# A change to a kernel

A Trainium2 kernel in raw Bass. Each change is traced through the code before it is run; then its result is given, and at the end why.

## The kernel

This version passes the check below.

~~~python
from contextlib import ExitStack
import numpy as np
import concourse.bass as bass
from concourse import mybir
P = 128
F = 32
S = 512
HALF = F // 2
N_SMALL = 8
N_GATHER = F - N_SMALL
GROUP = 16
CHUNKS = GROUP * N_GATHER // P
N_GROUPS = S // GROUP
RING = 18
BATCH = 64
GPB = BATCH // GROUP
N_BATCH = S // BATCH
QUADS = BATCH // 4
BLOCK = 128
N_BLOCK = S // BLOCK
KT = 4
T_SLOTS = 3
SHIFT = [(r + HALF) % F for r in range(F)]
ALU = mybir.AluOpType
ACT = mybir.ActivationFunctionType
F32 = mybir.dt.float32
F16 = mybir.dt.float16
BF16 = mybir.dt.bfloat16
I32 = mybir.dt.int32
U16 = mybir.dt.uint16
U8 = mybir.dt.uint8
def small_features(rows):
    return sorted(sorted(range(F), key=lambda f: (rows[f], f))[:N_SMALL])
def build(nc, rows, table, gather_ids, gather_base, small_ids, row_ids, low_mask, dense_mask,
          dense, identity, w1, b1, w2, b2, w3, out):
    small = small_features(rows)
    first_row = [sum(rows[:f]) for f in range(F)]
    H1 = w1.shape[2]
    H2 = w2.shape[2]
    M1, M2 = H1 // P, H2 // P
    RPP = row_ids.shape[1]
    small_parts = [rows[f] // RPP for f in small]
    with ExitStack() as ctx:
        def sb(name, shape, dt=F32):
            return ctx.enter_context(nc.sbuf_tensor(name, shape, dt))
        def psum(name, shape):
            return ctx.enter_context(nc.psum_tensor(name, shape, F32))
        def sem(name):
            return ctx.enter_context(nc.semaphore(name))
        ident = sb("ident", [P, P])
        raw_ids = sb("raw_ids", [P, N_GROUPS * CHUNKS], I32)
        base_ids = sb("base_ids", [P, N_GROUPS * CHUNKS], I32)
        row_of = sb("row_of", [P, N_GROUPS * CHUNKS], I32)
        rows_in = sb("rows_in", [P, RING, CHUNKS, P])
        small_bc = sb("small_bc", [P, N_SMALL, S], I32)
        small_half = sb("small_half", [P, 2, S], F16)
        row_num = sb("row_num", [P, RPP])
        tab = sb("tab", [P, T_SLOTS, RPP, P])
        tab_top = tab[:].rearrange("p b r d -> p b (r d)").bitcast(BF16).rearrange(
            "p b (r d h) -> p b r d h", d=P, h=2)[:, :, :, :, 1]
        tab_byte = tab[:].rearrange("p b r d -> p b (r d)").bitcast(U8).rearrange(
            "p b (w y) -> p b w y", y=4)
        byte1 = sb("byte1", [P, 2, RPP * P], BF16)
        byte0 = sb("byte0", [P, 2, RPP * P], BF16)
        onehot = sb("onehot", [P, 2, RPP, S], BF16)
        et_padded = sb("et_padded", [P, HALF + S * F])
        et = et_padded[:, HALF:].rearrange("p (s f) -> p s f", f=F)
        et_top = et_padded[:, HALF:].bitcast(BF16).rearrange("p (s f h) -> p s f h", f=F, h=2)
        et_low = et_padded[:, HALF:].bitcast(U16).rearrange("p (s f h) -> p s f h", f=F, h=2)
        mask_low = sb("mask_low", [P, HALF], I32)
        mask_dense = sb("mask_dense", [P, KT], I32)
        dense_at = sb("dense_at", [P, KT, S])
        own = sb("own", [P, 2, QUADS, F])
        packed = sb("packed", [P, 2, QUADS, HALF])
        z = sb("z", [P, 2, KT, BLOCK])
        w1_sb = sb("w1_sb", [P, KT, H1])
        w2_sb = sb("w2_sb", [P, M1, H2])
        w3_sb = sb("w3_sb", [P, M2])
        b1_sb = sb("b1_sb", [P, M1])
        b2_sb = sb("b2_sb", [P, M2])
        h1 = sb("h1", [P, M1, BLOCK])
        h2 = sb("h2", [P, M2, BLOCK])
        y_sb = sb("y_sb", [1, S])
        turned = psum("turned", [P, 2, 512])
        dots = psum("dots", [P, QUADS, 4, F])
        h1_ps = psum("h1_ps", [P, M1, BLOCK])
        h2y_ps = psum("h2y_ps", [P, 4, BLOCK])
        picked = dots[:].rearrange("p (b h c) s f -> p b h (c s f)", b=2, h=2)
        ids_loaded = sem("ids_loaded")
        rows_known = sem("rows_known")
        small_loaded = [sem(f"small_loaded{i}") for i in range(2)]
        consts_loaded = sem("consts_loaded")
        weights_loaded = sem("weights_loaded")
        dense_zeroed = sem("dense_zeroed")
        dense_loaded = sem("dense_loaded")
        tab_loaded = [sem(f"tab_loaded{i}") for i in range(T_SLOTS)]
        gathered = [sem(f"gathered{i}") for i in range(RING)]
        small_halved = sem("small_halved")
        onehot_made = sem("onehot_made")
        small_picked = sem("small_picked")
        small_placed = sem("small_placed")
        transposed = sem("transposed")
        placed_dve = sem("placed_dve")
        placed_act = sem("placed_act")
        products_done = sem("products_done")
        bytes_dve = sem("bytes_dve")
        bytes_act = sem("bytes_act")
        own_copied = sem("own_copied")
        shifted = sem("shifted")
        packed_ready = sem("packed_ready")
        spread_act = sem("spread_act")
        spread_dve = sem("spread_dve")
        z_ready = sem("z_ready")
        l1_done = sem("l1_done")
        h1_ready = sem("h1_ready")
        l2_done = sem("l2_done")
        h2_ready = sem("h2_ready")
        l3_done = sem("l3_done")
        y_copied = sem("y_copied")
        out_stored = sem("out_stored")
        block = ctx.enter_context(nc.Block())
        @block.sync
        def _(sp):
            sp.dma_start(raw_ids[:], gather_ids).then_inc(ids_loaded, 16)
            sp.dma_start(base_ids[:], gather_base).then_inc(ids_loaded, 16)
            def load_table(i):
                r0 = first_row[small[i]]
                n = small_parts[i]
                sp.dma_start(tab[0:n, i % T_SLOTS],
                             table[r0:r0 + n * RPP, :].rearrange("(p r) d -> p r d", r=RPP)
                             ).then_inc(tab_loaded[i % T_SLOTS], 16)
            load_table(0)
            sp.dma_start(small_bc[:, 1:, :], small_ids[1:, :].partition_broadcast(P)
                         ).then_inc(small_loaded[1], 16)
            for i in range(1, T_SLOTS):
                load_table(i)
            sp.dma_start(ident[:], identity).then_inc(consts_loaded, 16)
            sp.dma_start(mask_low[:], low_mask).then_inc(consts_loaded, 16)
            sp.dma_start(mask_dense[:], dense_mask).then_inc(consts_loaded, 16)
            sp.wait_ge(dense_zeroed, 1)
            for a in range(HALF):
                row = 32 * (a // KT) + a
                sp.dma_start(dense_at[row:row + 1, a % KT, :], dense[a:a + 1, :]
                             ).then_inc(dense_loaded, 16)
            for i in range(T_SLOTS, N_SMALL):
                sp.wait_ge(small_picked, i - T_SLOTS + 1)
                load_table(i)
            for dst, src in ((w1_sb, w1), (w2_sb, w2), (w3_sb, w3), (b1_sb, b1), (b2_sb, b2)):
                sp.dma_start(dst[:], src).then_inc(weights_loaded, 16)
            sp.wait_ge(y_copied, N_BLOCK)
            sp.dma_start(out, y_sb[:]).then_inc(out_stored, 16)
            sp.wait_ge(out_stored, 16)
        @block.gpsimd
        def _(pool):
            pool.wait_ge(rows_known, 1)
            for g in range(N_GROUPS):
                if g >= RING:
                    pool.wait_ge(transposed, g - RING + 1)
                for c in range(CHUNKS):
                    n = g * CHUNKS + c
                    nc.gpsimd.indirect_dma_start(
                        out=rows_in[:, g % RING, c, :], out_offset=None, in_=table,
                        in_offset=bass.IndirectOffsetOnAxis(ap=row_of[:, n:n + 1], axis=0)
                    ).then_inc(gathered[g % RING], 16)
        def place_group(copy, g):
            return copy(et[:, g * GROUP:(g + 1) * GROUP, 0:N_GATHER],
                        turned[:, g % 2, 0:GROUP * N_GATHER].rearrange("p (s f) -> p s f", s=GROUP))
        def spread(copy, k, q, s):
            col = (k % 2) * BATCH + s * QUADS
            return copy(z[32 * q:32 * q + 32, (k // 2) % 2, :, col:col + QUADS],
                        packed[32 * s:32 * s + 32, k % 2, :, KT * q:KT * q + KT]
                        .rearrange("p c k -> p k c"))
        @block.tensor
        def _(pe):
            for i in range(N_SMALL):
                pe.wait_ge(tab_loaded[i % T_SLOTS], 16 * (i // T_SLOTS + 1))
                if i >= 2:
                    pe.wait_ge(small_placed, 2 * (i - 1))
                n = small_parts[i]
                for r in range(RPP):
                    pe.wait_ge(onehot_made, i * RPP + r + 1)
                    nc.tensor.matmul(picked[:, i % 2, 0, :], tab_top[0:n, i % T_SLOTS, r],
                                     onehot[0:n, i % 2, r, :],
                                     start=(r == 0), stop=(r == RPP - 1))
                pe.wait_ge(bytes_dve, i + 1)
                pe.wait_ge(bytes_act, i + 1)
                for r in range(RPP):
                    for byte in (byte1, byte0):
                        mm = nc.tensor.matmul(picked[:, i % 2, 1, :],
                                              byte[0:n, i % 2, r * P:(r + 1) * P],
                                              onehot[0:n, i % 2, r, :],
                                              start=(r == 0 and byte is byte1),
                                              stop=(r == RPP - 1 and byte is byte0))
                mm.then_inc(small_picked, 1)
            def transpose_batch(k):
                for g in range(k * GPB, (k + 1) * GPB):
                    if g == 0:
                        pe.wait_ge(consts_loaded, 48)
                    pe.wait_ge(gathered[g % RING], 16 * CHUNKS * (g // RING + 1))
                    if g >= 2:
                        pe.wait_ge((placed_dve, placed_act)[g % 2], g // 2)
                    for c in range(CHUNKS):
                        mm = nc.tensor.transpose(turned[:, g % 2, c * P:(c + 1) * P],
                                                 rows_in[:, g % RING, c, :], ident[:])
                    mm.then_inc(transposed, 1)
            def products(k):
                if k == 0:
                    pe.wait_ge(small_placed, 2 * N_SMALL)
                else:
                    pe.wait_ge(own_copied, 4 * k)
                for g in range(k * GPB, (k + 1) * GPB):
                    pe.wait_ge((placed_dve, placed_act)[g % 2], g // 2 + 1)
                    for c in range((g % GPB) * 4, (g % GPB) * 4 + 4):
                        s0 = k * BATCH + 4 * c
                        four = et_padded[:, HALF + s0 * F:HALF + (s0 + 4) * F]
                        mm = nc.tensor.matmul(dots[:, c], four, four, start=True, stop=True)
                mm.then_inc(products_done, 1)
            def layer1(b):
                if b == 0:
                    pe.wait_ge(weights_loaded, 16 * 5)
                pe.wait_ge(z_ready, 2 * (b + 1))
                if b >= 1:
                    pe.wait_ge(h1_ready, M1 * b)
                for m in range(M1):
                    for t in range(KT):
                        mm = nc.tensor.matmul(h1_ps[:, m, :], w1_sb[:, t, m * P:(m + 1) * P],
                                              z[:, b % 2, t, :], start=(t == 0), stop=(t == KT - 1))
                mm.then_inc(l1_done, 1)
            def layers23(b):
                pe.wait_ge(h1_ready, M1 * (b + 1))
                if b >= 1:
                    pe.wait_ge(y_copied, b)
                for m in range(M2):
                    for t in range(M1):
                        mm = nc.tensor.matmul(h2y_ps[:, m, :], w2_sb[:, t, m * P:(m + 1) * P],
                                              h1[:, t, :], start=(t == 0), stop=(t == M1 - 1))
                mm.then_inc(l2_done, 1)
                pe.wait_ge(h2_ready, M2 * (b + 1))
                for t in range(M2):
                    mm = nc.tensor.matmul(h2y_ps[0:1, M2, :], w3_sb[:, t:t + 1], h2[:, t, :],
                                          start=(t == 0), stop=(t == M2 - 1))
                mm.then_inc(l3_done, 1)
            for k in range(N_BATCH):
                transpose_batch(k)
                if k >= 2:
                    if k % 2 == 0:
                        layer1(k // 2 - 1)
                    else:
                        layers23(k // 2 - 1)
                products(k)
            layer1(N_BLOCK - 1)
            layers23(N_BLOCK - 1)
        @block.scalar
        def _(act):
            act.dma_start(small_bc[:, 0:1, :], small_ids[0:1, :].partition_broadcast(P)
                          ).then_inc(small_loaded[0], 16)
            act.dma_start(row_num[:], row_ids).then_inc(small_loaded[0], 16)
            def place_small(i):
                act.wait_ge(small_picked, i + 1)
                nc.scalar.copy(et_top[:, :, N_GATHER + i, 1], picked[:, i % 2, 0, :]
                               ).then_inc(small_placed, 1)
                nc.scalar.copy(et_low[:, :, N_GATHER + i, 0], picked[:, i % 2, 1, :]
                               ).then_inc(small_placed, 1)
            for i in range(N_SMALL):
                if i == 0:
                    act.wait_ge(small_loaded[0], 32)
                if i == 1:
                    act.wait_ge(small_loaded[1], 16)
                if i >= 2:
                    act.wait_ge(onehot_made, RPP * (i - 1))
                nc.scalar.copy(small_half[:, i % 2, :], small_bc[:, i, :]).then_inc(small_halved, 1)
                act.wait_ge(tab_loaded[i % T_SLOTS], 16 * (i // T_SLOTS + 1))
                if i >= 2:
                    act.wait_ge(small_picked, i - 1)
                nc.scalar.mul(byte1[0:small_parts[i], i % 2, :], tab_byte[0:small_parts[i], i % T_SLOTS, :, 1], 256.0
                              ).then_inc(bytes_act, 1)
                if i >= 1:
                    place_small(i - 1)
            place_small(N_SMALL - 1)
            def relu1(b):
                act.wait_ge(l1_done, b + 1)
                if b >= 1:
                    act.wait_ge(l2_done, b)
                if b == 0:
                    act.wait_ge(weights_loaded, 16 * 5)
                for m in range(M1):
                    nc.scalar.activation(h1[:, m, :], h1_ps[:, m, :], ACT.Relu,
                                         bias=b1_sb[:, m:m + 1]).then_inc(h1_ready, 1)
            for k in range(N_BATCH):
                for g in range(k * GPB + 1, (k + 1) * GPB, 2):
                    act.wait_ge(transposed, g + 1)
                    place_group(nc.scalar.copy, g).then_inc(placed_act, 1)
                if k >= 2 and k % 2 == 0:
                    relu1(k // 2 - 1)
                act.wait_ge(products_done, k + 1)
                if k >= 2:
                    act.wait_ge(packed_ready, k - 1)
                for s in range(4):
                    nc.scalar.copy(own[32 * s:32 * s + 32, k % 2], dots[32 * s:32 * s + 32, :, s, :]
                                   ).then_inc(own_copied, 1)
                act.wait_ge(packed_ready, k + 1)
                if k % 2 == 0 and k // 2 >= 2:
                    act.wait_ge(l1_done, k // 2 - 1)
                for s in (0, 1):
                    for q in range(4):
                        spread(nc.scalar.copy, k, q, s).then_inc(spread_act, 1)
            relu1(N_BLOCK - 1)
        @block.vector
        def _(dve):
            nc.vector.memset(dense_at[:], 0.0).then_inc(dense_zeroed, 1)
            dve.wait_ge(ids_loaded, 32)
            nc.vector.tensor_tensor(row_of[:], raw_ids[:], base_ids[:], ALU.add
                                    ).then_inc(rows_known, 1)
            for i in range(N_SMALL):
                dve.wait_ge(small_halved, i + 1)
                if i >= 2:
                    dve.wait_ge(small_picked, i - 1)
                for r in range(RPP):
                    nc.vector.tensor_scalar(onehot[:, i % 2, r, :], small_half[:, i % 2, :],
                                            row_num[:, r:r + 1], None, ALU.is_equal
                                            ).then_inc(onehot_made, 1)
                dve.wait_ge(tab_loaded[i % T_SLOTS], 16 * (i // T_SLOTS + 1))
                nc.vector.tensor_copy(byte0[0:small_parts[i], i % 2, :], tab_byte[0:small_parts[i], i % T_SLOTS, :, 0]
                                      ).then_inc(bytes_dve, 1)
            def relu2(b):
                dve.wait_ge(l2_done, b + 1)
                if b >= 1:
                    dve.wait_ge(l3_done, b)
                if b == 0:
                    dve.wait_ge(weights_loaded, 16 * 5)
                for m in range(M2):
                    nc.vector.tensor_scalar(h2[:, m, :], h2y_ps[:, m, :], b2_sb[:, m:m + 1], 0.0,
                                            ALU.add, ALU.max).then_inc(h2_ready, 1)
                dve.wait_ge(l3_done, b + 1)
                nc.vector.tensor_copy(y_sb[0:1, b * BLOCK:(b + 1) * BLOCK], h2y_ps[0:1, M2, :]
                                      ).then_inc(y_copied, 1)
            for k in range(N_BATCH):
                for g in range(k * GPB, (k + 1) * GPB, 2):
                    dve.wait_ge(transposed, g + 1)
                    place_group(nc.vector.tensor_copy, g).then_inc(placed_dve, 1)
                if k >= 3 and k % 2 == 1:
                    relu2(k // 2 - 1)
                if k == 0:
                    dve.wait_ge(consts_loaded, 48)
                    dve.wait_ge(dense_loaded, 16 * HALF)
                dve.wait_ge(own_copied, 4 * (k + 1))
                if k >= 2:
                    dve.wait_ge(spread_act, 8 * (k - 1))
                    dve.wait_ge(spread_dve, 8 * (k - 1))
                nc.vector.stream_shuffle(packed[:, k % 2], own[:, k % 2, :, HALF:F], SHIFT
                                         ).then_inc(shifted, 1)
                dve.wait_ge(shifted, k + 1)
                nc.vector.copy_predicated(packed[:, k % 2],
                                          mask_low[:].unsqueeze(1).broadcast_to([P, QUADS, HALF]),
                                          own[:, k % 2, :, 0:HALF]).then_inc(packed_ready, 1)
                dve.wait_ge(packed_ready, k + 1)
                if k % 2 == 0 and k // 2 >= 2:
                    dve.wait_ge(l1_done, k // 2 - 1)
                for s in (2, 3):
                    for q in range(4):
                        spread(nc.vector.tensor_copy, k, q, s).then_inc(spread_dve, 1)
                dve.wait_ge(spread_act, 8 * (k + 1))
                dve.wait_ge(spread_dve, 8 * (k + 1))
                half = slice((k % 2) * BATCH, (k % 2 + 1) * BATCH)
                nc.vector.copy_predicated(
                    z[:, (k // 2) % 2, :, half],
                    mask_dense[:].unsqueeze(2).broadcast_to([P, KT, BATCH]),
                    dense_at[:, :, k * BATCH:(k + 1) * BATCH]).then_inc(z_ready, 1)
            relu2(N_BLOCK - 1)
def layout_constants(rows):
    gather_feats = [f for f in range(F) if f not in small_features(rows)]
    order = gather_feats + small_features(rows)
    first_row = np.concatenate([[0], np.cumsum(rows)[:-1]]).astype(np.int32)
    base = np.tile(first_row[gather_feats], S).reshape(N_GROUPS * CHUNKS, P).T
    pair = {}
    n = 0
    for i in range(F):
        for j in range(i + 1, F):
            pair[i, j] = n
            n += 1
    w1_rows = np.zeros((P, KT), np.int64)
    low_mask = np.zeros((P, HALF), np.int32)
    dense_mask = np.zeros((P, KT), np.int32)
    for a in range(HALF):
        q, k = a // KT, a % KT
        for r in range(F):
            if r == a:
                w1_rows[32 * q + r, k] = n + a
                dense_mask[32 * q + r, k] = 1
                continue
            lo, hi = (HALF + a, HALF + r) if r < a else (a, r)
            f, g = sorted((order[lo], order[hi]))
            w1_rows[32 * q + r, k] = pair[f, g]
            if r > a:
                low_mask[r::32, a] = 1
    return gather_feats, base, w1_rows, low_mask, dense_mask
def kernel(**inputs):
    import concourse.bacc as _bacc
    from concourse.bass_utils import run_bass_kernel_spmd as _run
    x = {k: np.asarray(v) for k, v in inputs.items()}
    tables = [x[f"tbl_{f}"] for f in range(F)]
    rows = [t.shape[0] for t in tables]
    small = small_features(rows)
    rpp = -(-max(rows[f] for f in small) // P)
    gather_feats, base, w1_rows, low_mask, dense_mask = layout_constants(rows)
    ids = x["ids"]
    def sample_order(a):
        return a.reshape(*a.shape[:-1], N_BATCH, QUADS, 4).swapaxes(-1, -2).reshape(a.shape)
    def tiles(w):
        return w.reshape(w.shape[0] // P, P, -1).transpose(1, 0, 2)
    arrays = {
        "table": np.concatenate(tables, axis=0),
        "gather_ids": ids[:, gather_feats].reshape(N_GROUPS * CHUNKS, P).T,
        "gather_base": base,
        "small_ids": ids[:, small].T,
        "row_ids": (np.arange(P)[:, None] * rpp + np.arange(rpp)).astype(np.float32),
        "low_mask": low_mask,
        "dense_mask": dense_mask,
        "dense": sample_order(x["dense_ctx"].T),
        "identity": np.eye(P, dtype=np.float32),
        "w1": x["W_top1"][w1_rows],
        "b1": x["b_top1"].reshape(-1, P).T,
        "w2": tiles(x["W_top2"]),
        "b2": x["b_top2"].reshape(-1, P).T,
        "w3": x["W_top3"].reshape(-1, P).T,
    }
    nc = _bacc.Bacc("TRN2", target_bir_lowering=False, num_devices=1)
    args = []
    for name, a in arrays.items():
        a = arrays[name] = np.ascontiguousarray(a)
        args.append(nc.dram_tensor(name, a.shape, mybir.dt.from_np(a.dtype), kind="ExternalInput").ap())
    out = nc.dram_tensor("out", (1, S), F32, kind="ExternalOutput").ap()
    build(nc, rows, *args, out)
    y = _run(nc, [arrays], core_ids=[0]).results[0]["out"]
    return y.reshape(N_BATCH, 4, QUADS).swapaxes(1, 2).reshape(S, 1)
~~~

## The check

Each version is built for the chip and then run in the instruction-level simulator with its race detector on. The run must end, and the outputs must be finite and agree with the reference within bounds. A version can fail by a data race, a semaphore race, a deadlock, NaN or inf, wrong values, a read of memory that it has not written, or a refusal by the build. The simulator fills memory that was never written with NaN and refuses most reads of bytes that still belong to an earlier tile.

## Change 1, to the kernel above

~~~diff
--- before.py
+++ after.py
@@ -105,14 +105,16 @@
         products_done = sem("products_done")
         bytes_dve = sem("bytes_dve")
         bytes_act = sem("bytes_act")
-        own_copied = sem("own_copied")
+        own_act = sem("own_act")
+        own_dve = sem("own_dve")
         shifted = sem("shifted")
         packed_ready = sem("packed_ready")
         spread_act = sem("spread_act")
         spread_dve = sem("spread_dve")
         z_ready = sem("z_ready")
         l1_done = sem("l1_done")
-        h1_ready = sem("h1_ready")
+        h1_act = sem("h1_act")
+        h1_dve = sem("h1_dve")
         l2_done = sem("l2_done")
         h2_ready = sem("h2_ready")
         l3_done = sem("l3_done")
@@ -165,6 +167,8 @@
         def place_group(copy, g):
             return copy(et[:, g * GROUP:(g + 1) * GROUP, 0:N_GATHER],
                         turned[:, g % 2, 0:GROUP * N_GATHER].rearrange("p (s f) -> p s f", s=GROUP))
+        def own_block(copy, k, s):
+            return copy(own[32 * s:32 * s + 32, k % 2], dots[32 * s:32 * s + 32, :, s, :])
         def spread(copy, k, q, s):
             col = (k % 2) * BATCH + s * QUADS
             return copy(z[32 * q:32 * q + 32, (k // 2) % 2, :, col:col + QUADS],
@@ -207,7 +211,8 @@
                 if k == 0:
                     pe.wait_ge(small_placed, 2 * N_SMALL)
                 else:
-                    pe.wait_ge(own_copied, 4 * k)
+                    pe.wait_ge(own_act, 2 * k)
+                    pe.wait_ge(own_dve, 2 * k)
                 for g in range(k * GPB, (k + 1) * GPB):
                     pe.wait_ge((placed_dve, placed_act)[g % 2], g // 2 + 1)
                     for c in range((g % GPB) * 4, (g % GPB) * 4 + 4):
@@ -215,19 +220,23 @@
                         four = et_padded[:, HALF + s0 * F:HALF + (s0 + 4) * F]
                         mm = nc.tensor.matmul(dots[:, c], four, four, start=True, stop=True)
                 mm.then_inc(products_done, 1)
-            def layer1(b):
-                if b == 0:
-                    pe.wait_ge(weights_loaded, 16 * 5)
-                pe.wait_ge(z_ready, 2 * (b + 1))
-                if b >= 1:
-                    pe.wait_ge(h1_ready, M1 * b)
-                for m in range(M1):
+            def layer1(b, half):
+                if half == 0:
+                    if b == 0:
+                        pe.wait_ge(weights_loaded, 16 * 5)
+                    pe.wait_ge(z_ready, 2 * (b + 1))
+                    if b >= 1:
+                        pe.wait_ge(h1_act, 2 * b)
+                        pe.wait_ge(h1_dve, 2 * b)
+                for m in range(half * M1 // 2, (half + 1) * M1 // 2):
                     for t in range(KT):
                         mm = nc.tensor.matmul(h1_ps[:, m, :], w1_sb[:, t, m * P:(m + 1) * P],
                                               z[:, b % 2, t, :], start=(t == 0), stop=(t == KT - 1))
-                mm.then_inc(l1_done, 1)
-            def layers23(b):
-                pe.wait_ge(h1_ready, M1 * (b + 1))
+                if half == 1:
+                    mm.then_inc(l1_done, 1)
+            def layer2(b):
+                pe.wait_ge(h1_act, 2 * (b + 1))
+                pe.wait_ge(h1_dve, 2 * (b + 1))
                 if b >= 1:
                     pe.wait_ge(y_copied, b)
                 for m in range(M2):
@@ -235,21 +244,32 @@
                         mm = nc.tensor.matmul(h2y_ps[:, m, :], w2_sb[:, t, m * P:(m + 1) * P],
                                               h1[:, t, :], start=(t == 0), stop=(t == M1 - 1))
                 mm.then_inc(l2_done, 1)
+            def layer3(b):
                 pe.wait_ge(h2_ready, M2 * (b + 1))
                 for t in range(M2):
                     mm = nc.tensor.matmul(h2y_ps[0:1, M2, :], w3_sb[:, t:t + 1], h2[:, t, :],
                                           start=(t == 0), stop=(t == M2 - 1))
                 mm.then_inc(l3_done, 1)
+            transpose_batch(0)
             for k in range(N_BATCH):
-                transpose_batch(k)
-                if k >= 2:
+                products(k)
+                b = k // 2 - 1
+                if b >= 0:
                     if k % 2 == 0:
-                        layer1(k // 2 - 1)
+                        layer1(b, 0)
                     else:
-                        layers23(k // 2 - 1)
-                products(k)
-            layer1(N_BLOCK - 1)
-            layers23(N_BLOCK - 1)
+                        layer2(b)
+                if k + 1 < N_BATCH:
+                    transpose_batch(k + 1)
+                if b >= 0:
+                    if k % 2 == 0:
+                        layer1(b, 1)
+                    else:
+                        layer3(b)
+            layer1(N_BLOCK - 1, 0)
+            layer1(N_BLOCK - 1, 1)
+            layer2(N_BLOCK - 1)
+            layer3(N_BLOCK - 1)
         @block.scalar
         def _(act):
             act.dma_start(small_bc[:, 0:1, :], small_ids[0:1, :].partition_broadcast(P)
@@ -277,33 +297,42 @@
                 if i >= 1:
                     place_small(i - 1)
             place_small(N_SMALL - 1)
+            def place(k):
+                for g in range(k * GPB + 1, (k + 1) * GPB, 2):
+                    act.wait_ge(transposed, g + 1)
+                    place_group(nc.scalar.copy, g).then_inc(placed_act, 1)
             def relu1(b):
+                if b == 0:
+                    act.wait_ge(weights_loaded, 16 * 5)
                 act.wait_ge(l1_done, b + 1)
                 if b >= 1:
                     act.wait_ge(l2_done, b)
-                if b == 0:
-                    act.wait_ge(weights_loaded, 16 * 5)
-                for m in range(M1):
+                for m in (0, 1):
                     nc.scalar.activation(h1[:, m, :], h1_ps[:, m, :], ACT.Relu,
-                                         bias=b1_sb[:, m:m + 1]).then_inc(h1_ready, 1)
-            for k in range(N_BATCH):
-                for g in range(k * GPB + 1, (k + 1) * GPB, 2):
-                    act.wait_ge(transposed, g + 1)
-                    place_group(nc.scalar.copy, g).then_inc(placed_act, 1)
-                if k >= 2 and k % 2 == 0:
-                    relu1(k // 2 - 1)
+                                         bias=b1_sb[:, m:m + 1]).then_inc(h1_act, 1)
+            def take_own(k):
                 act.wait_ge(products_done, k + 1)
                 if k >= 2:
                     act.wait_ge(packed_ready, k - 1)
-                for s in range(4):
-                    nc.scalar.copy(own[32 * s:32 * s + 32, k % 2], dots[32 * s:32 * s + 32, :, s, :]
-                                   ).then_inc(own_copied, 1)
+                for s in (0, 1):
+                    own_block(nc.scalar.copy, k, s).then_inc(own_act, 1)
+            def spread_half(k):
                 act.wait_ge(packed_ready, k + 1)
                 if k % 2 == 0 and k // 2 >= 2:
                     act.wait_ge(l1_done, k // 2 - 1)
                 for s in (0, 1):
                     for q in range(4):
                         spread(nc.scalar.copy, k, q, s).then_inc(spread_act, 1)
+            place(0)
+            for k in range(N_BATCH):
+                take_own(k)
+                if k + 2 < N_BATCH:
+                    place(k + 1)
+                spread_half(k)
+                if k + 2 == N_BATCH:
+                    place(k + 1)
+                if k >= 2 and k % 2 == 0:
+                    relu1(k // 2 - 1)
             relu1(N_BLOCK - 1)
         @block.vector
         def _(dve):
@@ -322,28 +351,35 @@
                 dve.wait_ge(tab_loaded[i % T_SLOTS], 16 * (i // T_SLOTS + 1))
                 nc.vector.tensor_copy(byte0[0:small_parts[i], i % 2, :], tab_byte[0:small_parts[i], i % T_SLOTS, :, 0]
                                       ).then_inc(bytes_dve, 1)
+            def place(k):
+                for g in range(k * GPB, (k + 1) * GPB, 2):
+                    dve.wait_ge(transposed, g + 1)
+                    place_group(nc.vector.tensor_copy, g).then_inc(placed_dve, 1)
+            def relu1(b):
+                dve.wait_ge(l1_done, b + 1)
+                if b >= 1:
+                    dve.wait_ge(l2_done, b)
+                for m in (2, 3):
+                    nc.vector.tensor_scalar(h1[:, m, :], h1_ps[:, m, :], b1_sb[:, m:m + 1], 0.0,
+                                            ALU.add, ALU.max).then_inc(h1_dve, 1)
             def relu2(b):
                 dve.wait_ge(l2_done, b + 1)
                 if b >= 1:
                     dve.wait_ge(l3_done, b)
-                if b == 0:
-                    dve.wait_ge(weights_loaded, 16 * 5)
                 for m in range(M2):
                     nc.vector.tensor_scalar(h2[:, m, :], h2y_ps[:, m, :], b2_sb[:, m:m + 1], 0.0,
                                             ALU.add, ALU.max).then_inc(h2_ready, 1)
+            def keep_y(b):
                 dve.wait_ge(l3_done, b + 1)
                 nc.vector.tensor_copy(y_sb[0:1, b * BLOCK:(b + 1) * BLOCK], h2y_ps[0:1, M2, :]
                                       ).then_inc(y_copied, 1)
-            for k in range(N_BATCH):
-                for g in range(k * GPB, (k + 1) * GPB, 2):
-                    dve.wait_ge(transposed, g + 1)
-                    place_group(nc.vector.tensor_copy, g).then_inc(placed_dve, 1)
-                if k >= 3 and k % 2 == 1:
-                    relu2(k // 2 - 1)
-                if k == 0:
-                    dve.wait_ge(consts_loaded, 48)
-                    dve.wait_ge(dense_loaded, 16 * HALF)
-                dve.wait_ge(own_copied, 4 * (k + 1))
+            def take_own(k):
+                dve.wait_ge(products_done, k + 1)
+                for s in (2, 3):
+                    own_block(nc.vector.tensor_copy, k, s).then_inc(own_dve, 1)
+            def pack(k):
+                dve.wait_ge(own_act, 2 * (k + 1))
+                dve.wait_ge(own_dve, 2 * (k + 1))
                 if k >= 2:
                     dve.wait_ge(spread_act, 8 * (k - 1))
                     dve.wait_ge(spread_dve, 8 * (k - 1))
@@ -353,6 +389,7 @@
                 nc.vector.copy_predicated(packed[:, k % 2],
                                           mask_low[:].unsqueeze(1).broadcast_to([P, QUADS, HALF]),
                                           own[:, k % 2, :, 0:HALF]).then_inc(packed_ready, 1)
+            def spread_half(k):
                 dve.wait_ge(packed_ready, k + 1)
                 if k % 2 == 0 and k // 2 >= 2:
                     dve.wait_ge(l1_done, k // 2 - 1)
@@ -366,7 +403,29 @@
                     z[:, (k // 2) % 2, :, half],
                     mask_dense[:].unsqueeze(2).broadcast_to([P, KT, BATCH]),
                     dense_at[:, :, k * BATCH:(k + 1) * BATCH]).then_inc(z_ready, 1)
+            place(0)
+            dve.wait_ge(consts_loaded, 48)
+            dve.wait_ge(dense_loaded, 16 * HALF)
+            dve.wait_ge(weights_loaded, 16 * 5)
+            for k in range(N_BATCH):
+                b = k // 2 - 1
+                take_own(k)
+                if b >= 0 and k % 2 == 1:
+                    relu2(b)
+                pack(k)
+                if k + 2 < N_BATCH:
+                    place(k + 1)
+                spread_half(k)
+                if k + 2 == N_BATCH:
+                    place(k + 1)
+                if b >= 0:
+                    if k % 2 == 0:
+                        relu1(b)
+                    else:
+                        keep_y(b)
+            relu1(N_BLOCK - 1)
             relu2(N_BLOCK - 1)
+            keep_y(N_BLOCK - 1)
 def layout_constants(rows):
     gather_feats = [f for f in range(F) if f not in small_features(rows)]
     order = gather_feats + small_features(rows)
~~~

### Trace

1. Hunks in order.
- Semaphores: `own_copied` becomes `own_act`/`own_dve`; `h1_ready` becomes `h1_act`/`h1_dve`.
- `own_block`: copy of `dots[32s:32s+32, :, s, :]` (PSUM) into `own`.
- PE `products`: waits on `own_act`, `own_dve` at 2k.
- PE `layer1` split in halves; `layers23` split into `layer2` and `layer3`; PE order changed.
- ACT: `take_own` does s = 0, 1; `relu1` does m = 0, 1 of `h1_ps`; order changed.
- DVE: new `relu1` (m = 2, 3 of `h1_ps`), `take_own` (s = 2, 3), `keep_y`, `pack`, `spread_half`; the const, dense and weight waits move ahead of the loop.

2. PSUM layout, per partition. `turned` is 2×512 fp32 = 2 banks. `dots` is 16×4×32×4 B = 8 KiB = 4 banks. `h2y_ps` is 4×128×4 B = 2 KiB = 1 bank. That is 7 of 8 banks, and `h1_ps` gets the remaining 2 KiB at most: M1×128×4 B ≤ 2048 gives M1 ≤ 4. The lines `for m in (0, 1)` and `for m in (2, 3)` fix M1 = 4 for the new code. So all four m slices of `h1_ps` sit in one bank on all 128 partitions.

3. `take_own` on two engines. Both wait `products_done >= k+1` and then read `dots` together. Is that a bank conflict? ACT reads partitions 0–31 and 32–63, DVE reads 64–95 and 96–127, each across all four banks. The Trainium skill's page "PSUM — Partial Sum Buffer" states that different quadrants of one bank ran clean between engines. The quadrants are disjoint, so the hardware rule is kept. PE overwrites `dots` in `products(k+1)` only after `own_act >= 2(k+1)` and `own_dve >= 2(k+1)`.

4. Overwrite of `own` slot k%2. ACT has `wait_ge(packed_ready, k - 1)`. DVE's `take_own(k)` has no such wait, but `spread_half(k-2)` on DVE already executed `wait_ge(packed_ready, k-1)` earlier in its stream. The readers of batch k−2 are finished by then. `pack(k)` waits both own counters before the shuffle.

5. First trips for deadlock. DVE now waits `weights_loaded >= 80` after `place(0)`. SP issues weights after `small_picked >= 5`, which the PE small-feature loop gives without the batch loop. DVE's small loop comes earlier in its stream, so no cycle forms.
- k=0: PE T(0): g=2 needs `placed_dve >= 1`, g=3 needs `placed_act >= 1`; both come from `place(0)`. `products(0)` follows, then T(1): g=4 needs `placed_dve >= 2` (met), g=6 needs 3, from DVE `place(1)` after `take_own(0)` and `pack(0)`, which need from other engines only `products_done >= 1` and `own_act >= 2`. g=7 needs `placed_act >= 3` from ACT `place(1)`, after `take_own(0)`. All are reachable.
- k=1: `products(1)` needs own counters at 2 and placements of g=4..7. Met.
- k=2 (b=0): `products(2)`, then `layer1(0, 0)` needs `z_ready >= 2`. That comes from DVE `spread_half(1)`, after `place(2)`, which needs T(2), issued in k=1. It also needs `spread_act >= 16` from ACT `spread_half(1)`. Reachable. T(3) then needs `place(3)` on both engines, which precedes their `relu1(0)`. Then `layer1(0, 1)` raises `l1_done` to 1.
- k=3: `products(3)`, then `layer2(0)` needs `h1_act`, `h1_dve >= 2`, given at the end of k=2. T(4) g=18 needs DVE `place(4)`, after `take_own(3)`, `relu2(0)` (`l2_done >= 1`, met) and `pack(3)`. `layer3(0)` needs `h2_ready`, met.
- k=6: `place(7)` comes after `spread_half(6)`, which waits `l1_done >= 2`, raised in k=4. `layer1(2, 0)` needs `z_ready >= 6` from k=5. T(7) completes, then `l1_done` = 3.
- Tail: `layer1(3, ·)` needs `z_ready >= 8`, h1 counters at 6. `layer2(3)` needs counters at 8 and `y_copied >= 3` from `keep_y(2)` at k=7. No wait is left unmet.

6. `relu1` on two engines. ACT: `act.wait_ge(l1_done, b + 1)`, then `activation(h1[:, m, :], h1_ps[:, m, :], ...)` for m = 0, 1, bytes 0–1023 of the bank. DVE: `dve.wait_ge(l1_done, b + 1)`, then `tensor_scalar(h1[:, m, :], h1_ps[:, m, :], ...)` for m = 2, 3, bytes 1024–2047 of the same bank. Both span partitions 0–127, so all four quadrants are shared. Does anything order the two?
- b=0, end of k=2. ACT's stream is `spread_half(2)`, `relu1(0)`. DVE's last wait on ACT is `spread_act >= 24`, which covers ACT's spreads but not the `relu1` behind them. ACT's last wait on DVE is `packed_ready >= 3`, which precedes DVE's `relu1(0)`.
- Neither `relu1` waits on `h1_act` or `h1_dve`; only PE reads those counters.
- b=3 in the tail: both engines sit at `l1_done >= 4` and are released by the same increment, so the reads start together.
The Trainium skill's page "PSUM — Partial Sum Buffer" states that a ScalarE read and a VectorE read on one bank and quadrant raise a collision even at disjoint columns, and that readers get wrong data. No line separates these two reads: this is a PSUM bank conflict on `h1_ps`. In the earlier code ACT alone read this bank.

7. Split of `layer1`. Half 0 writes m = 0, 1 after `h1_act`, `h1_dve >= 2b`, so the previous readers are done. Half 1 writes m = 2, 3 later; readers wait `l1_done`, attached to the last matmul of half 1. Each m group is complete over t = 0..3 before the next `start=True`, and the transposes between halves go to `turned`, other banks. Cleared bits touch only finished groups. `z` slot b%2 is rewritten at k = 2b+4 behind `l1_done >= b+1`.

8. `h1` and `h2y_ps`. Both `relu1` wait `l2_done >= b` before overwriting `h1`. `layer3(b)` writes the `h2y_ps` bank after `h2_ready >= M2(b+1)`; `keep_y(b)` reads after `l3_done`; `layer2(b+1)` waits `y_copied >= b+1`. DVE is the only reader of that bank. `b1_sb` and `b2_sb` on DVE are behind the weight wait ahead of the loop. The new DVE operands are one PSUM input and an SBUF pointer scalar, which is legal.

9. Semaphore counts. Each new counter has one incrementing engine, two per batch or block, and the waits use multiples of 2. No wait can be met by the wrong increment.

10. Weighing. No deadlock, unwritten read or illegal operand turned up, and the shared reads of `dots` are in separate quadrants. The unordered ACT and DVE reads of the single `h1_ps` bank exist for every block, first at b = 0 at the end of k = 2. The remaining doubt is whether the detector counts read against read in one bank. The forecast is a data race in the form of a PSUM bank conflict.

Verdict before the run: it fails with a data race (chance of passing: 20 in 100).

### Result

The version failed with a data race.

~~~text
PsumBankConflict: PSUM bank conflict (core 0): DVE READ(h1_ps) and the earlier Activation READ(h1_ps) both use PSUM bank 6, partitions 0-31, and nothing orders them: the earlier instruction is Activation instruction #74 and engine DVE is only synchronized with Activation instructions through #72.
Prior Instruction I-1275 : ACT Activation out=[dt.float32@h1_set+128:[[512, 128], [1, 128]]] in=[dt.float32@h1_ps_set+128:[[512, 128], [1, 128]], dt.float32@b1_sb_set+1:[[4, 128], [1, 1]], 1, 0] func=ActivationFunctionType.Relu  update:S[h1_act]++1
Current Instruction I-1552 : DVE TensorScalarPtr wait:S[l1_done]>=1 out=[dt.float32@h1_set+256:[[512, 128], [1, 128]]] in=[dt.float32@h1_ps_set+256:[[512, 128], [1, 128]], dt.float32@b1_sb_set+2:[[4, 128], [1, 1]], 0] op0=AluOpType.add reverse0=False op1=AluOpType.max reverse1=False apply_transpose=False is_tensor_scalar_addr=False is_scalar_tensor_tensor=False is_tensor_tensor_scan=False negate_second_output=False  update:S[h1_dve]++1
~~~

## Trying a fix

Step 6 found this: ACT's `relu1(0)` read of `h1_ps` slice 1 (I-1275, Activation #74) and DVE's read of slice 2 (I-1552) share bank 6, and DVE knows Activation only through #72. The repair must order DVE's reads after both Activation reads; all eight banks are in use.

~~~diff
--- before.py
+++ after.py
@@ -360,4 +360,5 @@
                 if b >= 1:
                     dve.wait_ge(l2_done, b)
+                dve.wait_ge(h1_act, 2 * (b + 1))
                 for m in (2, 3):
                     nc.vector.tensor_scalar(h1[:, m, :], h1_ps[:, m, :], b1_sb[:, m:m + 1], 0.0,
~~~

`h1_act` reaches 2(b+1) only after both ACT reads of block b. The reverse order across blocks runs through `layer1(b + 1, 0)`, which waits for `h1_dve`. The new risk is a deadlock, but before its `relu1(b)` ACT needs only `packed_ready`, transposes and layer counts that DVE and PE supply earlier. The `dots` reads stay in separate quadrants, so no second conflict is expected. Chance of passing: 92 in 100.

The patched version passed the check.

The run confirms that one wait on `h1_act` orders the reads; the patched version was not run on a chip. The patch cures the fault and keeps the split of `relu1`, but gives up the overlap of its two halves. "must order" is too strong: reads in separate quadrants, as in `take_own`, would also do, untested here. "needs only" is false: ACT also waits for `products_done` and `weights_loaded`.

## Why change 1 failed

The deciding rule is that two engines may not use one PSUM bank and quadrant at once, even as readers of disjoint columns. It comes from the Trainium skill's page "PSUM — Partial Sum Buffer", which says a chip raises `PSUM_COLLISION` and colliding readers mostly get wrong data, so a chip would be harmed when the reads overlap (not run). Before the change ACT alone read `h1_ps`.

The trace in hindsight. Step 6 decided it, using the one-bank size of `h1_ps` from step 2. M1 = 4 in step 2 was inferred from the loops and the bank total, since the shape of `w1` is not printed; the step of 512 in the message confirms it. The result settles the doubt of step 10: the detector counts read against read in one bank. The patched version keeps the split `take_own` of step 3 and the PE reordering of step 5, so the simulator accepts both; a chip was not run.

To carry over. When the evacuation of a PSUM tile is split between ScalarE and VectorE, work out the bank and the 32-partition quadrants each engine reads. If both engines touch the same quadrant of one 2 KiB bank, a split by columns does not separate them: either something must order one access after the other, directly or through a third engine, or the split must be by quadrant or by bank. The same holds where one of the two accesses is a write.
